# A change to a kernel

A Trainium2 kernel in raw Bass. Each change is traced through the code before it is run; then its result is given, and at the end why.

## The inputs

From the reference program:

~~~python
kernel_name = 'mk_early_fusion_d2_tok_img768_r4_c6d47e'
~~~

The reference program's inputs, by name, type and shape:

~~~text
x: float32 [32, 3, 96, 96]
txt: float32 [32, 32, 192]
L0_tok_ln_gamma: float32 [3840]
L0_tok_ln_beta: float32 [3840]
L0_tok_w: float32 [3840, 192]
L0_tok_b: float32 [192]
L0_attn_sp_w: float32 [16, 192]
L0_attn_sp_b: float32 [16]
L0_attn_in_w: float32 [576, 192]
L0_attn_in_b: float32 [576]
L0_attn_out_w: float32 [192, 192]
L0_attn_out_b: float32 [192]
L0_attn_qw: float32 []
L0_ffn_gate_weight: float32 [16, 192]
L0_ffn_Wg: float32 [16, 768, 192]
L0_ffn_Wu: float32 [16, 768, 192]
L0_ffn_Wd: float32 [16, 192, 768]
L0_ffn_Ws_g: float32 [384, 192]
L0_ffn_Ws_u: float32 [384, 192]
L0_ffn_Ws_d: float32 [192, 384]
L1_attn_W: float32 [4, 192, 192]
L1_attn_b: float32 [4, 192]
L1_attn_bn_gamma: float32 [4, 192]
L1_attn_bn_beta: float32 [4, 192]
L1_attn_bn_mean: float32 [4, 192]
L1_attn_bn_var: float32 [4, 192]
L1_ffn_P: float32 [8, 192, 16]
L1_ffn_C: float32 [8, 64, 16]
L1_ffn_W1: float32 [8, 64, 16, 32]
L1_ffn_b1: float32 [8, 64, 32]
L1_ffn_W2: float32 [8, 64, 32, 16]
L1_ffn_b2: float32 [8, 64, 16]
L1_ffn_G1: float32 [128, 64]
L1_ffn_g1b: float32 [64]
L1_ffn_G2: float32 [64, 192]
L1_ffn_g2b: float32 [192]
~~~

## The kernel

This version passes the check below. Parts that the changes do not touch are left out, as marked.

~~~python
from contextlib import ExitStack
import numpy as np
import concourse.bass as bass
from concourse import mybir
F32 = mybir.dt.float32
BF16 = mybir.dt.bfloat16
I32 = mybir.dt.int32
ALU = mybir.AluOpType
ACT = mybir.ActivationFunctionType
AX = mybir.AxisListType.X
ds = bass.ds
B, NI, NT, D = 32, 36, 32, 192
S = NI + NT
T = B * S
KD, DK = 2, 96
SL, NSL = 272, T // 272
BPS = SL // S
H, DH = 12, 16
HC = 3
# ... lines 20 to 22 left out
E, CAP, F, FS = 16, 272, 768, 384
SW = 91
ST = [SW, SW, CAP - 2 * SW]
FC, FSC = F // 128, FS // 128
SS, R, M, HH, G = 8, 16, 64, 32, 64
# ... lines 28 to 30 left out
BIG = 3.0e38
LN_EPS = 1e-5
def batches(ap):
    return ap.rearrange("p (b s) -> p b s", s=S)
def tokens_stage(nc, sb, ps, sem, dram, hT):
    with ExitStack() as st:
# ... lines 37 to 54 left out
        s_small, s_w, s_x, s_h = sem("t_small"), sem("t_w"), sem("t_x"), sem("t_h")
# ... lines 56 to 60 left out
        def _(sp):
# ... lines 62 to 67 left out
            sp.dma_start(hT[:], dram["h0"]).then_inc(s_h, 16)
# ... lines 69 to 72 left out
        def _(act):
# ... lines 74 to 77 left out
            act.wait_ge(s_h, 16)
            act.sem_inc(s_sq, 1)
            act.sem_inc(s_done, 1)
            with act.Fori(0, NPSL) as i:
                act.wait_ge(s_xc, i + 1)
                act.activation(xsq[:], xc[:], ACT.Square).then_inc(s_sq, 1)
# ... lines 84 to 86 left out
                for k in range(KD):
                    act.activation(
                        batches(hT[:, k, :])[:, ds(i * 8, 8), 0:NI],
                        tmp[:, k, :].rearrange("p (b s) -> p b s", s=NI),
                        ACT.Identity, bias=bias[:, k:k + 1]).then_inc(s_done, 1)
        @block.vector
        def _(dve):
            dve.wait_ge(s_small, 65)
            dve.wait_ge(s_w, 32)
            for k in range(5):
                if k:
                    dve.wait_ge(s_gw, NPC * k)
                for c in range(NPC):
# ... lines 100 to 102 left out
                    else:
                        dve.scalar_tensor_tensor(gw[:, c, :], w[:, c, k, :], gam[:, c, k:k + 1],
                                                 gw[:, c, :], ALU.mult, ALU.add).then_inc(s_gw, 1)
            dve.wait_ge(s_biasp, 1)
            dve.tensor_tensor(bias[:], p_bias[:], tb[:], ALU.add).then_inc(s_bias, 1)
# ... lines 108 to 124 left out
        def _(pe):
# ... lines 126 to 134 left out
            pe.sem_inc(s_out, 1)
# ... lines 136 to 153 left out
def layernorm_stage(nc, sb, ps, sem, dram, hT, xn, name, spent=None):
    with ExitStack() as st:
# ... lines 156 to 165 left out
        s_c, s_mean, s_cen, s_sq, s_var = (sem(name + x) for x in ("c", "mean", "cen", "sq", "var"))
        s_sd, s_rstd, s_spr, s_xn = (sem(name + x) for x in ("sd", "rstd", "spr", "xn"))
        block = st.enter_context(nc.Block())
        cols = [slice(j * SL, (j + 1) * SL) for j in range(NSL)]
# ... lines 170 to 182 left out
        def _(act):
            for j in range(NSL):
# ... lines 185 to 187 left out
                act.activation(sq[:, j % 2], xn[:, :, cols[j]], ACT.Square).then_inc(s_sq, 1)
# ... lines 189 to 192 left out
        def _(dve):
            for j in range(NSL):
                dve.wait_ge(s_mean, j + 1)
                dve.tensor_tensor(xn[:, :, cols[j]], hT[:, :, cols[j]],
# ... lines 197 to 200 left out
            for j in range(NSL):
                dve.wait_ge(s_spr, j + 1)
                dve.tensor_tensor(xn[:, :, cols[j]], xn[:, :, cols[j]],
# ... lines 204 to 206 left out
        def _(pe):
# ... lines 208 to 214 left out
            for j in range(NSL):
                if j >= 2:
                    pe.wait_ge(s_cen, j - 1)
                for k in range(KD):
                    mm = pe.matmul(p_mean[j % 2][:], mean_w[:], hT[:, k, cols[j]],
# ... lines 220 to 224 left out
            pe.wait_ge(s_rstd, 1)
            for j in range(NSL):
                if j >= 2:
# ... lines 228 to 234 stand in the diff
        bs = sb(st, "qs_b", [N, 3])
        row_w = sb(st, "qs_row_w", [N, 2 * NSL - 1])
        spread = sb(st, "qs_spread", [NSL, NSL, DK])
# ... lines 238 to 240 left out
        p_a = [ps(st, f"qs_p_a{j}", [N, SL]) for j in range(2)]
        p_b = [ps(st, f"qs_p_b{j}", [N, SL]) for j in range(2)]
        p_n = ps(st, "qs_p_n", [NSL, SL])
        p_s = [ps(st, f"qs_p_s{j}", [N, SL]) for j in range(2)]
        s_c, s_p, s_re, s_im, s_sq = (sem("qs_" + x) for x in ("c", "p", "re", "im", "sq"))
# ... lines 246 to 251 stand in the diff
            sp.dma_start(w[:], dram["sp_w"]).then_inc(s_c, 16)
            sp.dma_start(bs[:], dram["sp_b"]).then_inc(s_c, 16)
        @block.gpsimd
# ... lines 255 to 257 left out
            pool.memset(row_w[:, NSL - 1:NSL], 1.0).then_inc(s_c, 1)
        @block.scalar
        def _(act):
# ... lines 261 to 267 stand in the diff
                act.activation(sq[:, j % 2], p_a[j % 2][:], ACT.Square,
                               bias=bs[:, 0:1]).then_inc(s_sq, 1)
            act.wait_ge(s_n, NSL)
            act.activation(nrm[:], p_n[:], ACT.Sqrt).then_inc(s_nrm, 1)
        @block.vector
        def _(dve):
# ... lines 274 to 280 stand in the diff
            dve.wait_ge(s_inv, 1)
            dve.reciprocal(inv[:], inv[:]).then_inc(s_inv, 1)
            dve.wait_ge(s_re, NSL)
# ... lines 284 to 291 stand in the diff
            def squared_norm(j):
                pe.wait_ge(s_sq, j + 1)
                pe.matmul(p_n[:], row_w[:, NSL - 1 - j:2 * NSL - 1 - j], sq[:, j % 2],
                          start=(j == 0), stop=(j == NSL - 1)).then_inc(s_n, 1)
            pe.wait_ge(s_c, 50)
            for j in range(NSL):
# ... lines 298 to 300 left out
                for p, v in ((p_a, 0), (p_b, 1)):
                    for k in range(KD):
                        mm = pe.matmul(p[j % 2][:], w[:, k, v, :], xn[:, k, cols[j]],
# ... lines 304 to 308 left out
            pe.wait_ge(s_inv, 2)
            for j in range(NSL):
                if j >= 2:
# ... lines 312 to 318 stand in the diff
        w_qk = sb(st, "at_w_qk", [DK, KD, 2, HC, 128])
        b_qk = sb(st, "at_b_qk", [128, 2, HC])
        w_v = sb(st, "at_w_v", [DK, KD, D])
        b_v = sb(st, "at_b_v", [S, D])
        w_o = sb(st, "at_w_o", [DK, KD, D])
        b_o = sb(st, "at_b_o", [DK, KD])
        qw = sb(st, "at_qw", [128, 1])
        gate = sb(st, "at_gate", [128, 2])
# ... lines 327 to 356 stand in the diff
        p_out = p_b[0:DK, 0:KD * S].rearrange("p (k s) -> p k s", k=KD)
# ... lines 358 to 363 stand in the diff
        s_s1, s_max, s_mt, s_qm, s_s2, s_prob = n("s1"), n("max"), n("mt"), n("qm"), n("s2"), n("prob")
        s_pv, s_rden, s_ctx, s_q, s_rq, s_qout = n("pv"), n("rden"), n("ctx"), n("q"), n("rq"), n("qout")
        s_ct, s_ctxT, s_f, s_h = n("ct"), n("ctxT"), n("f"), n("h")
        block = st.enter_context(nc.Block())
        @block.sync
        def _(sp):
            for t, name in ((w_qk, "w_qk"), (b_qk, "b_qk"), (w_v, "w_v"), (b_v, "b_v"), (w_o, "w_o"),
                            (b_o, "b_o"), (qw, "qw"), (ident, "ident")):
                sp.dma_start(t[:], dram[name]).then_inc(s_c, 16)
        @block.gpsimd
        def _(pool):
            for j in range(2):
# ... lines 376 to 387 stand in the diff
                g, v, c = m // 6, m // HC % 2, m % HC
                act.wait_ge(s_proj, 12 * i + m + 1)
                act.activation(qk[g][v][:, c, :], p_proj[m % 2], ACT.Identity, bias=b_qk[:, v, c:c + 1],
                               scale=0.25 if v == 0 else 1.0).then_inc(s_qk, 1)
            def step(b, i):
                at, j = GB * i + b + 1, b % 2
                act.wait_ge(s_xt, at)
# ... lines 395 to 419 stand in the diff
            act.mul(w_o[:], w_o[:], gate[0:DK, 1:2]).then_inc(s_gate, 1)
            act.mul(b_o[:], b_o[:], gate[0:DK, 1:2]).then_inc(s_gate, 1)
            act.mul(b_qk[:, 0], b_qk[:, 0], 0.25).then_inc(s_gate, 1)
            act.wait_ge(s_gate, 7)
            with act.Fori(0, NB) as i:
                act.wait_ge(s_h, GB * i + 1)
                for m in range(12):
                    project(m, i)
                for b in range(GB):
                    step(b, i)
# ... lines 430 to 454 stand in the diff
                dve.reciprocal(rden[:], p_ctx[:, :, DH]).then_inc(s_rden, 1)
                dve.reciprocal(rq[:], p_q[:, D:D + 1]).then_inc(s_rq, 1)
                dve.wait_ge(s_rden, at)
                if b >= 2:
                    dve.wait_ge(s_ct, at - 2)
                dve.tensor_tensor(ctx[j][:].rearrange("p (h d) -> p h d", h=H), p_ctx[:, :, 0:DH],
                                  rden[:].unsqueeze(2).broadcast_to([S, H, DH]),
# ... lines 462 to 466 left out
            def add(b, i):
                at = GB * i + b + 1
                dve.wait_ge(s_f, at)
                for k in range(KD):
                    hb = hT[:, k, ds(i * GB * S + b * S, S)]
# ... lines 472 to 478 stand in the diff
            dve.sem_inc(s_gate, 1)
            dve.wait_ge(s_gate, 7)
            dve.sem_inc(s_h, 1)
# ... lines 482 to 489 stand in the diff
                normalise(GB - 1, i)
                add(GB - 1, i)
        @block.tensor
# ... lines 493 to 516 stand in the diff
                if b >= 1:
                    pe.wait_ge(s_vaug, at - 1)
                for k in range(KD):
                    mm = pe.matmul(p_vx[:, 0, :], xg[:, g, k, mine], w_v[:, k, :], start=(k == 0),
                                   stop=(k == KD - 1))
# ... lines 522 to 533 stand in the diff
                pe.wait_ge(s_max, at)
                if b >= 2:
                    pe.wait_ge(s_h, at - 1)
                for c in range(HC):
                    mm = pe.transpose(maxT[:, c, :], nmax[j][:, c].rearrange("p g e -> p (g e)"),
                                      ident[0:S, 0:S])
                mm.then_inc(s_mt, 1)
            def shifted_scores(b, i):
# ... lines 542 to 548 stand in the diff
                pe.wait_ge(s_vaug, at)
# ... lines 550 to 556 stand in the diff
                pe.wait_ge(s_xtok, at)
                pe.matmul(p_q, fexp[j][:], xtok[j][:], start=True, stop=True).then_inc(s_q, 1)
# ... lines 559 to 567 stand in the diff
                pe.wait_ge(s_qout, at)
                pe.wait_ge(s_ctxT, at)
                for k in range(KD):
                    pe.matmul(p_out[:, k, :], qout[j][:, k * DK:(k + 1) * DK], ident_w[:],
                              start=True, stop=False)
                    for kk in range(KD):
# ... lines 574 to 581 stand in the diff
                for m in range(12):
                    project(m, i)
                pe.wait_ge(s_qk, 12 * i + 12)
                for b in range(GB):
# ... lines 586 to 593 stand in the diff
                    if b >= 1:
                        finish(b - 1, i)
                weigh(GB - 1, i)
                turn(GB - 1, i)
                pe.wait_ge(s_h, GB * (i + 1))
                finish(GB - 1, i)
def route_stage(nc, sb, ps, sem, dram, xn, score, thr):
    with ExitStack() as st:
# ... lines 602 to 608 left out
        ident = sb(st, "rt_ident", [128, 128])
# ... lines 610 to 614 left out
        sg = sb(st, "rt_sg", [128, FSC, SL])
        hid = sb(st, "rt_hid", [128, FSC, SL])
        yx = sb(st, "rt_yx", [S, 2, BPS, D])
# ... lines 618 to 623 left out
        s_c, s_logit, s_score = n("const"), n("logit"), n("score")
        s_cand, s_cnt, s_tot, s_keep, s_thr = n("cand"), n("cnt"), n("tot"), n("keep"), n("thr")
        s_xs, s_gu, s_sg, s_hid, s_yxp, s_yx, s_st = (n("xs"), n("gu"), n("sg"), n("hid"), n("yxp"),
                                                      n("yx"), n("stored"))
        rows = dram["rows"].rearrange("(i q p) d -> p i q d", p=S, q=BPS)
        y = dram["y"].rearrange("(i q p) d -> p i q d", p=S, q=BPS)
        block = st.enter_context(nc.Block())
        @block.sync
        def _(sp):
            for t, name in ((w_r, "w_r"), (same, "same"), (bit_i, "bit_i"), (bit_f, "bit_f"),
                            (w_g, "ws_g"), (w_u, "ws_u"), (w_d, "ws_d"), (ident, "ident")):
                sp.dma_start(t[:], dram[name]).then_inc(s_c, 16)
            sp.sem_inc(s_st, 16)
            with sp.Fori(0, NSL) as i:
                sp.wait_ge(s_yx, BPS * (i + 1))
                sp.dma_start(y[:, ds(i, 1)].squeeze(1), yx[:, 0]).then_inc(s_st, 16)
                sp.dma_start(rows[:, ds(i, 1)].squeeze(1), yx[:, 1]).then_inc(s_st, 16)
            sp.wait_ge(s_st, 16 + 32 * NSL)
        @block.gpsimd
        def _(pool):
            pool.memset(thr[:], 0).then_inc(s_thr, 1)
            pool.sem_inc(s_yxp, BPS)
            with pool.Fori(0, NSL) as i:
                pool.wait_ge(s_yxp, BPS * (i + 1))
                pool.tensor_copy(xs[:], xn[:, :, ds(i * SL, SL)]).then_inc(s_xs, 1)
        @block.scalar
        def _(act):
            act.wait_ge(s_logit, 1)
            act.activation(score[:], p_r[:], ACT.Sigmoid).then_inc(s_score, 1)
            with act.Fori(0, NSL) as i:
                for c in range(FSC):
                    act.wait_ge(s_gu, FSC * i + c + 1)
                    act.wait_ge(s_hid, FSC * i + 1)
                    act.activation(sg[:, c, :], p_g[c % 2][:], ACT.Silu).then_inc(s_sg, 1)
                act.wait_ge(s_st, 32 * i + 16)
                for q in range(BPS):
                    act.wait_ge(s_yxp, BPS * (i + 1) + q + 1)
                    act.copy(yx[:, :, q, :], p_yx[q % 2][:]).then_inc(s_yx, 1)
        @block.vector
        def _(dve):
            dve.sem_inc(s_hid, 1)
            dve.wait_ge(s_c, 8 * 16)
            dve.wait_ge(s_score, 1)
            with dve.Fori(0, NSL) as i:
                for b in range(4):
                    at = 4 * i + b + 1
                    dve.wait_ge(s_thr, at)
                    dve.tensor_tensor(cand[:], thr[:], bit_i[:, ds(4 * i + b, 1)],
# ... lines 672 to 675 left out
                    if b < FSC:
                        dve.wait_ge(s_sg, FSC * i + b + 1)
# ... lines 678 to 685 left out
        def _(pe):
# ... lines 687 to 696 left out
            with pe.Fori(0, NSL) as i:
# ... lines 698 to 707 left out
                for q in range(BPS):
                    mine = slice(q * S, (q + 1) * S)
                    if q >= 2:
                        pe.wait_ge(s_yx, BPS * i + q - 1)
# ... lines 712 to 719 left out
def compact_stage(nc, sb, ps, sem, dram, score, thr, index, weight):
    NBT = T // S
    V = 5
    with ExitStack() as st:
        ident = sb(st, "cp_ident", [128, 128])
# ... lines 725 to 755 left out
        s_c, s_d, s_cnt, s_p1, s_sel, s_p2, s_slot, s_pT = (n("const"), n("dve"), n("cnt"), n("p1"), n("sel"),
                                                            n("p2"), n("slot"), n("pT"))
# ... lines 758 to 769 left out
        def _(dve):
            done = [0]
            def step(ins):
                done[0] += 1
                ins.then_inc(s_d, 1)
# ... lines 775 to 787 left out
            dve.tensor_tensor(sel[:], above[:], equal[:], ALU.add).then_inc(s_sel, 1)
            dve.wait_ge(s_sel, 1)
            dve.tensor_tensor_scan(run[:], ones[:], sel[:], 0.0, ALU.mult, ALU.add).then_inc(s_sel, 1)
# ... lines 791 to 794 left out
            dve.tensor_scalar(sel[:], run[:], -1.0, None, ALU.add).then_inc(s_slot, 1)
# ... lines 796 to 818 left out
            dve.sem_inc(s_use, 1)
# ... lines 820 to 860 left out
def experts_stage(nc, sb, ps, sem, dram, index, weight):
    with ExitStack() as st:
        ident = sb(st, "ex_ident", [128, 128])
        rows = sb(st, "ex_rows", [SW, E, 3, D])
        w_gu = [sb(st, f"ex_w_gu{u}", [DK, KD, 2, F]) for u in range(2)]
        w_d = [sb(st, f"ex_w_d{u}", [128, FC, D]) for u in range(2)]
        mine = [sb(st, f"ex_mine{u}", [SW, 3, D]) for u in range(2)]
        wts = [sb(st, f"ex_wts{u}", [SW, 3]) for u in range(2)]
        xT = [sb(st, f"ex_xT{u}", [DK, KD, CAP]) for u in range(2)]
        sg = sb(st, "ex_sg", [128, 2, CAP])
# ... lines 871 to 877 left out
        s_c, s_got, s_w, s_mine = n("const"), [n("got0"), n("got1")], [n("w0"), n("w1")], n("mine")
        s_xp, s_x, s_gu, s_sg, s_hid = n("xp"), n("x"), n("gu"), n("sg"), n("hid")
# ... lines 880 to 882 left out
        def _(sp):
            sp.dma_start(ident[:], dram["ident"]).then_inc(s_c, 16)
            sp.sem_inc(s_yp, 6)
            with sp.Fori(0, E // 2) as i:
                for u in range(2):
                    sp.wait_ge(s_yp, 6 * i + 3 * (u + 1))
                    sp.dma_start(w_gu[u][:], dram["we_gu"][ds(2 * i + u, 1)].squeeze(0)).then_inc(s_w[u], 16)
                    sp.dma_start(w_d[u][:], dram["we_d"][ds(2 * i + u, 1)].squeeze(0)).then_inc(s_w[u], 16)
        @block.gpsimd
        def _(pool):
            pool.wait_ge(s_blank, 1)
            for e in range(E):
                if e >= 2:
                    pool.wait_ge(s_got[e % 2], 48 * (e // 2))
                for r in range(3):
                    pool.indirect_dma_start(
                        out=rows[0:ST[r], e, r, :], out_offset=None, in_=dram["rows"],
                        in_offset=bass.IndirectOffsetOnAxis(ap=index[0:ST[r], e, r:r + 1], axis=0),
                        bounds_check=T - 1).then_inc(s_got[e % 2], 16)
            pool.sem_inc(s_yo, 2)
            for e in range(E):
                pool.wait_ge(s_y, e + 1)
                if e >= 1:
                    pool.wait_ge(s_add, 48 * e)
                    pool.sem_inc(s_yo, 1)
                for r in range(3):
                    pool.indirect_dma_start(
                        out=dram["y"], in_=yo[e % 2][0:ST[r], r, :], in_offset=None,
                        out_offset=bass.IndirectOffsetOnAxis(ap=index[0:ST[r], e, r:r + 1], axis=0),
                        bounds_check=T - 1, compute_op=ALU.add).then_inc(s_add, 16)
            pool.wait_ge(s_add, 48 * E)
        @block.scalar
        def _(act):
            act.sem_inc(s_x, 2 * KD)
            with act.Fori(0, E // 2) as i:
                def load(u):
# ... lines 919 to 921 left out
                    act.copy(mine[u][:], rows[:, ds(e, 1)].squeeze(1)).then_inc(s_mine, 1)
                    act.copy(wts[u][:], weight[:, ds(e, 1)].squeeze(1)).then_inc(s_mine, 1)
                def turn(u):
                    e = 2 * i + u
                    for k in range(KD):
                        act.wait_ge(s_xp, 3 * KD * e + 3 * (k + 1) + 1)
                        act.copy(xT[u][:, k, :], p_x[k][:]).then_inc(s_x, 1)
                load(0)
                for u in range(2):
                    e = 2 * i + u
                    turn(u)
                    for f in range(FC):
# ... lines 934 to 937 left out
                        act.activation(sg[:, f % 2, :], p_g[f % 2][:], ACT.Silu).then_inc(s_sg, 1)
        @block.vector
        def _(dve):
            dve.memset(rows[:, :, 2, :], 0.0).then_inc(s_blank, 1)
            dve.sem_inc(s_hid, 2)
            dve.sem_inc(s_free, 2)
            with dve.Fori(0, E // 2) as i:
                for u in range(2):
                    e = 2 * i + u
                    for f in range(FC):
                        dve.wait_ge(s_sg, FC * e + f + 1)
# ... lines 949 to 956 left out
                    dve.sem_inc(s_y, 1)
        @block.tensor
        def _(pe):
            pe.wait_ge(s_c, 16)
            pe.sem_inc(s_xp, 1)
            with pe.Fori(0, E // 2) as i:
                for u in range(2):
                    e = 2 * i + u
                    pe.wait_ge(s_mine, 4 * i + 2 * (u + 1))
                    for k in range(KD):
                        pe.wait_ge(s_x, KD * e + k + 3)
                        for r in range(3):
                            pe.transpose(p_x[k][:, r * SW:r * SW + ST[r]],
                                         mine[u][0:ST[r], r, k * DK:(k + 1) * DK],
                                         ident[0:ST[r], 0:ST[r]]).then_inc(s_xp, 1)
# ... lines 972 to 987 left out
def merge_stage(nc, sb, ps, sem, dram, hT):
    NBT = T // S
    with ExitStack() as st:
        ident = sb(st, "mg_ident", [128, 128])
        rows = sb(st, "mg_rows", [S, NBT, D])
        now = [sb(st, f"mg_now{j}", [S, D]) for j in range(2)]
        p_t = [ps(st, f"mg_p_t{j}", [DK, KD, S]) for j in range(2)]
        s_in, s_now, s_p, s_h = (sem("mg_" + x) for x in ("in", "now", "p", "h"))
# ... lines 996 to 1026 left out
def spikes_stage(nc, sb, ps, sem, dram, hT, xn):
    with ExitStack() as st:
# ... lines 1029 to 1047 left out
        s_c, s_sd, s_par, s_xg, s_qp, s_q, s_kvp, s_kv = (n("const"), n("sd"), n("par"), n("xg"), n("qp"),
                                                          n("q"), n("kvp"), n("kv"))
        s_ktp, s_kt, s_xap, s_xa, s_op, s_o, s_h = (n("ktp"), n("kt"), n("xap"), n("xa"), n("op"), n("o"),
# ... lines 1051 to 1117 left out
        def _(pe):
# ... lines 1119 to 1128 left out
            with pe.Fori(0, NSL) as i:
# ... lines 1130 to 1151 left out
                pe.wait_ge(s_xa, BPS * (i + 1) + 1)
# ... lines 1153 to 1160 left out
def lookup_stage(nc, sb, ps, sem, dram, xn, zmov, w1mov):
    HT = T // 2
    with ExitStack() as st:
        w_p = sb(st, "lk_w_p", [DK, KD, SS * R])
        keys = sb(st, "lk_keys", [SS * R, SS * M])
        ident = sb(st, "lk_ident", [128, 128])
# ... lines 1167 to 1186 left out
        p_s = [ps(st, f"lk_p_s{j}", [128, SS * M]) for j in range(2)]
        p_t = [ps(st, f"lk_p_t{j}", [96, SS, 128], BF16) for j in range(4)]
        n = lambda x: sem("lk_" + x)
        s_c, s_w1, s_v, s_pz, s_z, s_split = n("const"), n("w1"), n("v"), n("pz"), n("z"), n("split")
# ... lines 1191 to 1230 left out
        def _(pool):
# ... lines 1232 to 1234 left out
            pool.sem_inc(s_sp, 1)
            def work(tiles, before):
                for j, at in tiles:
                    pool.wait_ge(s_sp, at)
                    pool.tensor_copy(zt[:], z[:, ds((at - 1) * 128, 128)]).then_inc(s_zt, 1)
# ... lines 1240 to 1253 left out
        def _(act):
            for j in range(NSL):
                act.wait_ge(s_pz, j + 1)
                act.copy(z[:, j * SL:(j + 1) * SL], p_z[j % 2][:]).then_inc(s_z, 1)
            act.sem_inc(s_w, 2)
            act.sem_inc(s_tp, 2)
            act.sem_inc(s_out[0], 16)
            act.sem_inc(s_out[1], 16)
            def work(tiles, before):
                for j, at in tiles:
                    act.wait_ge(s_sp, at + 1)
                    act.wait_ge(s_w, at)
                    act.copy(sc[j][:].rearrange("p s m -> p (s m)"), p_s[j][:]).then_inc(s_sc, 1)
                for j, at in tiles:
                    act.wait_ge(s_dif, at)
                    act.activation(ex[j][:], ex[j][:], ACT.Exp).then_inc(s_ex, 1)
                for j, at in before:
                    act.wait_ge(s_tp, at + 2)
                    act.wait_ge(s_out[j], (at + 1 - j) * 8)
                    act.copy(wT[j][:, 0:SS, :], p_t[2 * j][:]).then_inc(s_ta, 1)
# ... lines 1274 to 1278 left out
                for j, at in tiles:
                    act.wait_ge(s_r0, at)
                    act.copy(wp[j][:, :, 1, :], rest[j][:]).then_inc(s_p1, 1)
            pairs(act, work)
        @block.vector
        def _(dve):
            done = [0]
            def step(ins):
                done[0] += 1
                ins.then_inc(s_v, 1)
                dve.wait_ge(s_v, done[0])
            def split(parts, x, r, s_all):
# ... lines 1291 to 1294 left out
                dve.sem_inc(s_all, 1)
# ... lines 1296 to 1303 left out
            dve.sem_inc(s_td, 2)
            def work(tiles, before):
                for j, at in tiles:
                    dve.wait_ge(s_sc, at)
                    dve.memset(gate[:, 2 * j:2 * j + 1], 0.0)
                    for s in range(SS):
                        ins = dve.max(best[j][:, s, :], sc[j][:, s, :])
                    ins.then_inc(s_rank, 1)
# ... lines 1312 to 1316 left out
                    for s in range(SS):
                        ins = dve.match_replace(marked[j][:, s, :], best[j][:, s, :], sc[j][:, s, :], -BIG)
                    ins.then_inc(s_rank, 1)
                for j, at in before:
                    dve.wait_ge(s_ta, at)
                    dve.tensor_copy(wT[j][:, SS:2 * SS, :], p_t[2 * j + 1][:]).then_inc(s_td, 1)
                for j, at in tiles:
# ... lines 1324 to 1328 left out
                    dve.tensor_reduce(den[j][:], ex[j][:], AX, ALU.add).then_inc(s_norm, 1)
# ... lines 1330 to 1336 left out
        def _(pe):
# ... lines 1338 to 1346 left out
            def work(tiles, before):
                for j, at in tiles:
                    pe.wait_ge(s_zt, at)
                    pe.wait_ge(s_w, at)
                    pe.matmul(p_s[j][:], zt[:], keys[:], start=True, stop=True).then_inc(s_sp, 1)
# ... lines 1352 to 1359 left out
def mixture_stage(nc, sb, ps, sem, dram, hT, zmov, w1mov, out):
    NC = SS * 16
    CG = 4
    with ExitStack() as st:
# ... lines 1364 to 1384 left out
        s_c, s_b, s_wt = n("const"), n("b"), [n(f"wt{s}") for s in range(SS)]
# ... lines 1386 to 1391 left out
        def _(sp):
# ... lines 1393 to 1398 left out
            with sp.Fori(1, NX) as i:
                for s in range(SS):
                    sp.wait_ge(s_quad, NC // 4 * (i - 1) + 4 * s + 6)
                    sp.dma_start(wts[:, 2 * s:2 * s + 2, :],
                                 dram["wt"][:, 2 * s:2 * s + 2, ds(i * XSTEP, XW)]).then_inc(s_wt[s], 16)
        @block.gpsimd
        def _(pool):
            pool.sem_inc(s_stored, 1)
            with pool.Fori(0, NX) as i:
                pool.wait_ge(s_res, KD * (i + 1) + 2)
                pool.dma_start(out[:, :, ds(i * XSTEP, XW)], res[:]).then_inc(s_out, 16)
                pool.wait_ge(s_out, 16 * (i + 1))
                pool.sem_inc(s_stored, 1)
        @block.scalar
        def _(act):
            act.wait_ge(s_c, 7 * 16)
            act.sem_inc(s_g, 3)
            act.sem_inc(s_gg, 1)
            with act.Fori(0, NX) as i:
                def collect(s):
                    act.wait_ge(s_quad, NC // 4 * i + 4 * s + 4 + 2)
                    act.wait_ge(s_pg, SS * i + s + 1)
                    act.copy(comb[s % 2][:], p_c[:]).then_inc(s_comb, 1)
# ... lines 1422 to 1432 left out
        def _(dve):
# ... lines 1434 to 1441 left out
            dve.sem_inc(s_hw, CG)
            dve.sem_inc(s_res, KD)
            with dve.Fori(0, NX) as i:
# ... lines 1445 to 1450 left out
                for k in range(KD):
                    dve.wait_ge(s_p2, KD * i + k + 3)
                    dve.scalar_tensor_tensor(res[:, k, :], p_res[k][0:DK, :], g2b[:, k:k + 1],
                                             hT[:, k, ds(i * XSTEP, XW)], ALU.add, ALU.add).then_inc(s_res, 1)
        @block.tensor
        def _(pe):
            pe.wait_ge(s_c, 7 * 16)
            pe.wait_ge(s_b, 6)
            pe.sem_inc(s_quad, 2)
            pe.sem_inc(s_pg, 2)
            pe.sem_inc(s_p2, KD)
            with pe.Fori(0, NX) as i:
# ... lines 1463 to 1484 left out
                def hidden(m):
                    pe.wait_ge(s_g, NC * i + m + 1)
                    pe.matmul(p_h[m % 3][:], w1mov[:, m // 16, m % 16 * 128:(m % 16 + 1) * 128],
                              zmov[:, m // 16, ds(i * XSTEP, XW)], start=True, stop=True).then_inc(s_ph, 1)
# ... lines 1489 to 1508 left out
def fusion_program(nc, dram, out):
    with ExitStack() as ctx:
        def sb(st, name, shape, dt=F32):
            return st.enter_context(nc.sbuf_tensor(name, shape, dt))
        def ps(st, name, shape, dt=F32):
            return st.enter_context(nc.psum_tensor(name, shape, dt))
# ... lines 1515 to 1519 left out
        hT = sb(ctx, "hT", [DK, KD, T])
        dram["rows"] = nc.dram_tensor("rows", (T, D), F32, kind="Internal").ap()
        dram["y"] = nc.dram_tensor("y", (T, D), F32, kind="Internal").ap()
        dram["wt"] = nc.dram_tensor("wt", (96, 2 * SS, T), BF16, kind="Internal").ap()
        halves = ctx.enter_context(ExitStack())
# ... lines 1525 to 1534 stand in the diff
            index, weight = sb(st, "index", [SW, E, 3], I32), sb(st, "weight", [SW, E, 3])
            with ExitStack() as search:
                xn = sb(search, "xn2", [DK, KD, T])
                score, thr = sb(search, "score", [128, SL]), sb(search, "thr", [128, 1], I32)
                layernorm_stage(nc, sb, ps, sem, dram, hT, xn, "ln2_")
                route_stage(nc, sb, ps, sem, dram, xn, score, thr)
                compact_stage(nc, sb, ps, sem, dram, score, thr, index, weight)
            experts_stage(nc, sb, ps, sem, dram, index, weight)
        merge_stage(nc, sb, ps, sem, dram, hT)
        with ExitStack() as st:
            xn = sb(st, "xn3", [DK, KD, T])
            layernorm_stage(nc, sb, ps, sem, dram, hT, xn, "ln3_", spent)
            spikes_stage(nc, sb, ps, sem, dram, hT, xn)
        with ExitStack() as st:
            zmov, w1mov = sb(st, "zmov", [KZ, SS, T], BF16), sb(st, "w1mov", [KZ, SS, M * HH], BF16)
            with ExitStack() as look:
                xn = sb(look, "xn4", [DK, KD, T])
                layernorm_stage(nc, sb, ps, sem, dram, hT, xn, "ln4_")
                lookup_stage(nc, sb, ps, sem, dram, xn, zmov, w1mov)
            mixture_stage(nc, sb, ps, sem, dram, hT, zmov, w1mov, out)
# ... lines 1555 to 1571 left out
def _feature_major(w):
    return np.ascontiguousarray(w.T.reshape(KD, DK, -1).transpose(1, 0, 2))
def _columns(v):
    return np.ascontiguousarray(v.reshape(KD, DK).T)
def layouts(a):
# ... lines 1577 to 1590 left out
    pl["cnt"] = np.repeat(count.reshape(NPC, PC).T[:, :, None], PC, 2)
    pl["tok_b"] = _columns(a["L0_tok_b"])
    h0 = np.zeros((D, B, S), np.float32)
    h0[:, :, NI:] = a["txt"].transpose(2, 0, 1)
    pl["h0"] = h0.reshape(KD, DK, T).transpose(1, 0, 2)
# ... lines 1596 to 1598 left out
def layer0(a, pl):
# ... lines 1600 to 1604 left out
    def heads(rows, fill):
        rest = np.zeros((H, 16) + rows.shape[1:], rows.dtype)
        rest[:, 0] = fill
        return np.concatenate([rows.reshape((H, DH) + rows.shape[1:]), rest], 1).reshape(
            (HC, 128) + rows.shape[1:])
    wq, wk = heads(w[0:D], 0), heads(w[D:2 * D], 0)
    wqk = np.stack([wq, wk]).reshape(2, HC, 128, KD, DK)
    pl["w_qk"] = wqk.transpose(4, 3, 0, 1, 2)
    pl["b_qk"] = np.stack([heads(b[0:D], 0), heads(b[D:2 * D], 1)]).transpose(2, 0, 1)
# ... lines 1614 to 1672 left out
    dram = {k[3:]: nc.dram_tensor(k, v.shape, mybir.dt.from_np(v.dtype), kind="ExternalInput").ap()
            for k, v in arrays.items()}
# ... lines 1675 to 1679 left out
~~~

## The check

Each version is built for the chip and then run in the instruction-level simulator with its race detector on. The run must end, and the outputs must be finite and agree with the reference within bounds. A version can fail by a data race, a semaphore race, a deadlock, NaN or inf, wrong values, a read of memory that it has not written, or a refusal by the build. The simulator fills memory that was never written with NaN and refuses most reads of bytes that still belong to an earlier tile. The race detector takes semaphore waits and drains, with what follows from them, as order. Queue order serves between TensorE's matmuls and transposes, except in the row-tile case below; on another engine it does not order a compute instruction's write after an earlier compute instruction's read, whatever the distance. It also counts as data races, when nothing orders them, two engines on one PSUM bank and 32-partition quadrant, reads included; two matmuls from different row tiles of one tiling mode into one bank and quadrant; and two Pool instructions in which different Q7 cores both read or both write the same 16 partitions, the cores being counted from each operand's start partition. A wait on an engine's compute instruction covers its earlier compute instructions. Most reads of SBUF or PSUM bytes last written under another tensor's name are refused, padding included.

## Change 1, to the kernel above

~~~diff
--- before.py
+++ after.py
@@ -228,7 +228,7 @@
                     pe.wait_ge(s_xn, j - 1)
                 pe.matmul(p_rstd[j % 2][:], spread[:, j, :], rstd[:],
                           start=True, stop=True).then_inc(s_spr, 1)
-def qstate_stage(nc, sb, ps, sem, dram, xn, st_re, st_im):
+def qstate_stage(nc, sb, ps, sem, dram, xn, state):
     N = 16
     with ExitStack() as st:
         w = sb(st, "qs_w", [DK, KD, 2, N])
@@ -246,6 +246,7 @@
         s_n, s_nrm, s_inv, s_spr, s_q = (sem("qs_" + x) for x in ("n", "nrm", "inv", "spr", "q"))
         block = st.enter_context(nc.Block())
         cols = [slice(j * SL, (j + 1) * SL) for j in range(NSL)]
+        mine = [slice(j * BPS, (j + 1) * BPS) for j in range(NSL)]
         @block.sync
         def _(sp):
             sp.dma_start(spread[:], dram["spread"]).then_inc(s_c, 16)
@@ -261,7 +262,7 @@
             act.wait_ge(s_c, 50)
             for j in range(NSL):
                 act.wait_ge(s_p, j + 1)
-                act.activation(st_re[:, cols[j]], p_a[j % 2][:], ACT.Identity,
+                act.activation(state[:, mine[j], 0], batches(p_a[j % 2][:]), ACT.Identity,
                                bias=bs[:, 0:1]).then_inc(s_re, 1)
                 if j >= 2:
                     act.wait_ge(s_n, j - 1)
@@ -274,7 +275,7 @@
             dve.wait_ge(s_c, 50)
             for j in range(NSL):
                 dve.wait_ge(s_p, j + 1)
-                dve.tensor_scalar(st_im[:, cols[j]], p_b[j % 2][:], bs[:, 1:2], bs[:, 2:3],
+                dve.tensor_scalar(state[:, mine[j], 1], batches(p_b[j % 2][:]), bs[:, 1:2], bs[:, 2:3],
                                   ALU.add, ALU.mult).then_inc(s_im, 1)
             dve.wait_ge(s_nrm, 1)
             dve.tensor_scalar(inv[:], nrm[:], 1e-8, None, ALU.add).then_inc(s_inv, 1)
@@ -284,8 +285,8 @@
             dve.wait_ge(s_im, NSL)
             for j in range(NSL):
                 dve.wait_ge(s_spr, j + 1)
-                for v in (st_re, st_im):
-                    dve.tensor_tensor(v[:, cols[j]], v[:, cols[j]], p_s[j % 2][:],
+                for v in range(2):
+                    dve.tensor_tensor(state[:, mine[j], v], state[:, mine[j], v], batches(p_s[j % 2][:]),
                                       ALU.mult).then_inc(s_q, 1)
         @block.tensor
         def _(pe):
@@ -312,7 +313,7 @@
                     pe.wait_ge(s_q, 2 * (j - 1))
                 pe.matmul(p_s[j % 2][:], spread[:, j, 0:N], inv[:],
                           start=True, stop=True).then_inc(s_spr, 1)
-def attention_stage(nc, sb, ps, sem, dram, hT, xn, st_re, st_im):
+def attention_stage(nc, sb, ps, sem, dram, hT, xn, state):
     GB = 2 * BPS
     NB = NSL // 2
     with ExitStack() as st:
@@ -327,30 +328,31 @@
         ident = sb(st, "at_ident", [128, 128])
         ident_w = sb(st, "at_ident_w", [S, S])
         xg = sb(st, "at_xg", [DK, 2, KD, SL])
-        sg = sb(st, "at_sg", [16, 2, SL])
+        sg = sb(st, "at_sg", [16, GB, S])
         qk = [[sb(st, f"at_qk{g}{v}", [128, HC, SL]) for v in range(2)] for g in range(2)]
         vaug = [sb(st, f"at_vaug{j}", [S, H, DH + 1]) for j in range(2)]
         xtok = [sb(st, f"at_xtok{j}", [S, D + 1]) for j in range(2)]
         fsq = sb(st, "at_fsq", [S, 2, S])
         fid = sb(st, "at_fid", [S, S])
         fexp = [sb(st, f"at_fexp{j}", [S, S]) for j in range(2)]
+        kbd = [sb(st, f"at_kbd{j}", [128, HC, 4, S]) for j in range(2)]
+        qbd = [sb(st, f"at_qbd{j}", [128, HC, 4, S]) for j in range(2)]
         nmax = [sb(st, f"at_nmax{j}", [S, HC, 4, 32]) for j in range(2)]
-        qm = [sb(st, f"at_qm{j}", [128, HC, S]) for j in range(2)]
-        prob = [sb(st, f"at_prob{j}", [S, 4, HC, S]) for j in range(2)]
+        prob = [sb(st, f"at_prob{j}", [S, HC, 4, S]) for j in range(2)]
         rden = sb(st, "at_rden", [S, H])
         ctx = [sb(st, f"at_ctx{j}", [S, D]) for j in range(2)]
         rq = sb(st, "at_rq", [S, 1])
         qout = [sb(st, f"at_qout{j}", [S, D]) for j in range(2)]
         ctxT = [sb(st, f"at_ctxT{j}", [DK, KD, S]) for j in range(2)]
-        p_s = ps(st, "at_p_s", [S, 4, 512])
+        p_s = ps(st, "at_p_s", [S, HC, 512])
         p_vx = ps(st, "at_p_vx", [S, 2, D])
         p_a = ps(st, "at_p_a", [128, 512])
         p_b = ps(st, "at_p_b", [128, 512])
+        p_t = ps(st, "at_p_t", [DK, KD, S])
         p_co = ps(st, "at_p_co", [S, 512])
-        scores = p_s[:, :, 0:HC * S].rearrange("p g (c s) -> p g c s", c=HC)
+        scores = p_s[:, :, 0:4 * S].rearrange("p c (g s) -> p c g s", g=4)
         maxT = p_b[:, 0:HC * S].rearrange("p (c s) -> p c s", c=HC)
-        overlap = p_a[0:S, 0:2 * S].rearrange("p (v s) -> p v s", v=2)
-        p_ctxT = p_a[0:DK, 0:KD * S].rearrange("p (k s) -> p k s", k=KD)
+        overlap = p_a[0:S, 0:2 * S]
         p_ctx = p_co[:, 0:H * (DH + 1)].rearrange("p (h d) -> p h d", h=H)
         p_q = p_co[:, 204:204 + D + 1]
         p_proj = [p_a[:, 0:SL], p_b[:, 0:SL]]
@@ -358,6 +360,7 @@
         n = lambda x: sem("at_" + x)
         s_c, s_gate = n("const"), n("gate")
         s_xg, s_sg = n("xg"), n("sg")
+        s_kbd, s_go = n("kbd"), n("go")
         s_proj, s_qk = n("proj"), n("qk")
         s_vaug, s_xt, s_xtok = n("vaug"), n("xt"), n("xtok")
         s_ov, s_fsq, s_fid, s_fexp = n("ov"), n("fsq"), n("fid"), n("fexp")
@@ -376,12 +379,27 @@
                 pool.memset(vaug[j][:], 1.0).then_inc(s_c, 1)
                 pool.memset(xtok[j][:], 1.0).then_inc(s_c, 1)
                 pool.memset(nmax[j][:], 0.0).then_inc(s_c, 1)
+                pool.memset(kbd[j][:], 0.0).then_inc(s_c, 1)
+                pool.memset(qbd[j][:], 0.0).then_inc(s_c, 1)
+            pool.wait_ge(s_c, 8 * 16 + 10)
             with pool.Fori(0, NB) as i:
-                pool.wait_ge(s_h, GB * i + 1)
+                pool.wait_ge(s_ov, GB * i + 1)
                 for g in range(2):
                     pool.tensor_copy(xg[:, g], xn[:, :, ds(i * 2 * SL + g * SL, SL)]).then_inc(s_xg, 1)
-                pool.tensor_copy(sg[:], st_re[:, ds(i * 2 * SL, 2 * SL)].rearrange(
-                    "p (g t) -> p g t", g=2)).then_inc(s_sg, 1)
+                pool.tensor_copy(sg[:], state[:, ds(i * GB, GB), 0, :]).then_inc(s_sg, 1)
+                pool.wait_ge(s_sg, i + 1)
+                for b in range(GB):
+                    mine = slice((b % BPS) * S, (b % BPS + 1) * S)
+                    if b % BPS == 0:
+                        pool.wait_ge(s_qk, 12 * i + 6 * (b // BPS + 1))
+                    if b >= 2:
+                        pool.wait_ge(s_s1, GB * i + b - 1)
+                    pool.sem_inc(s_go, 1)
+                    for r in range(4):
+                        rows = slice(32 * r, 32 * r + 32)
+                        ins = pool.tensor_copy(kbd[b % 2][rows, :, r, :], qk[b // BPS][1][rows, :, mine])
+                    ins.then_inc(s_kbd, 1)
+                pool.wait_ge(s_kbd, GB * (i + 1))
         @block.scalar
         def _(act):
             def project(m, i):
@@ -395,25 +413,25 @@
                 if b >= 2:
                     act.wait_ge(s_q, at - 2)
                 act.copy(xtok[j][:, 0:D], p_vx[:, 1, :]).then_inc(s_xtok, 1)
-                act.wait_ge(s_ov, at)
+                act.wait_ge(s_ov, at + 1)
                 if b >= 1:
                     act.wait_ge(s_fid, at - 1)
-                act.activation(fsq[:], overlap, ACT.Square).then_inc(s_fsq, 1)
+                act.activation(fsq[:].rearrange("p v s -> p (v s)"), overlap, ACT.Square).then_inc(s_fsq, 1)
                 if b >= 1:
                     turn(b - 1, i)
-                act.wait_ge(s_fid, at)
-                act.activation(fexp[j][:], fid[:], ACT.Exp).then_inc(s_fexp, 1)
                 act.wait_ge(s_s2, at)
                 if b >= 2:
                     act.wait_ge(s_pv, at - 2)
                 act.activation(prob[j][:], scores, ACT.Exp).then_inc(s_prob, 1)
+                act.wait_ge(s_fid, at)
+                act.activation(fexp[j][:], fid[:], ACT.Exp).then_inc(s_fexp, 1)
             def turn(b, i):
                 at, j = GB * i + b + 1, b % 2
                 act.wait_ge(s_ct, at)
                 if b >= 2:
                     act.wait_ge(s_f, at - 2)
-                act.copy(ctxT[j][:], p_ctxT).then_inc(s_ctxT, 1)
-            act.wait_ge(s_c, 8 * 16 + 6)
+                act.copy(ctxT[j][:], p_t[:]).then_inc(s_ctxT, 1)
+            act.wait_ge(s_c, 8 * 16 + 10)
             act.activation(gate[:, 0:1], qw[:], ACT.Sigmoid).then_inc(s_gate, 1)
             act.wait_ge(s_gate, 3)
             act.mul(ident_w[:], ident[0:S, 0:S], gate[0:S, 0:1]).then_inc(s_gate, 1)
@@ -430,25 +448,26 @@
                 turn(GB - 1, i)
         @block.vector
         def _(dve):
+            def maxima(b, i):
+                dve.wait_ge(s_s1, GB * i + b + 1)
+                dve.tensor_reduce(nmax[b % 2][:, :, :, DH], scores, AX, ALU.max, negate=True).then_inc(s_max, 1)
             def step(b, i):
                 at, j, g = GB * i + b + 1, b % 2, b // BPS
                 mine = slice((b % BPS) * S, (b % BPS + 1) * S)
-                dve.wait_ge(s_s1, at)
-                dve.tensor_reduce(nmax[j][:, :, :, DH].rearrange("p c g -> p g c"), scores, AX, ALU.max,
-                                  negate=True).then_inc(s_max, 1)
+                dve.wait_ge(s_mt, at)
+                if b >= 2:
+                    dve.wait_ge(s_s2, at - 2)
+                for r in range(4):
+                    rows = slice(32 * r, 32 * r + 32)
+                    ins = dve.tensor_tensor(qbd[j][rows, :, r, :], maxT[rows], qk[g][0][rows, :, mine], ALU.add)
+                ins.then_inc(s_qm, 1)
                 dve.wait_ge(s_xtok, at)
                 if b >= 2:
                     dve.wait_ge(s_pv, at - 2)
                 dve.tensor_tensor(vaug[j][:, :, 0:DH], p_vx[:, 0, :].rearrange("p (h d) -> p h d", h=H),
                                   b_v[:].rearrange("p (h d) -> p h d", h=H), ALU.add).then_inc(s_vaug, 1)
                 dve.wait_ge(s_fsq, at)
-                if b >= 1:
-                    dve.wait_ge(s_fexp, at - 1)
                 dve.tensor_tensor(fid[:], fsq[:, 0], fsq[:, 1], ALU.add).then_inc(s_fid, 1)
-                dve.wait_ge(s_mt, at)
-                if b >= 2:
-                    dve.wait_ge(s_s2, at - 2)
-                dve.tensor_tensor(qm[j][:], maxT, qk[g][0][:, :, mine], ALU.add).then_inc(s_qm, 1)
             def normalise(b, i):
                 at, j = GB * i + b + 1, b % 2
                 dve.wait_ge(s_q, at)
@@ -472,7 +491,7 @@
                     ins = dve.scalar_tensor_tensor(hb, p_out[:, k, :], b_o[:, k:k + 1], hb,
                                                    ALU.add, ALU.add)
                 ins.then_inc(s_h, 1)
-            dve.wait_ge(s_c, 8 * 16 + 6)
+            dve.wait_ge(s_c, 8 * 16 + 10)
             dve.wait_ge(s_gate, 1)
             dve.tensor_scalar(gate[:, 1:2], gate[:, 0:1], -1.0, 1.0, ALU.mult, ALU.add).then_inc(s_gate, 1)
             dve.wait_ge(s_gate, 2)
@@ -482,8 +501,10 @@
             with dve.Fori(0, NB) as i:
                 dve.wait_ge(s_qk, 12 * i + 12)
                 for b in range(GB):
+                    maxima(b, i)
                     if b >= 1:
                         normalise(b - 1, i)
+                        dve.wait_ge(s_fexp, GB * i + b)
                     step(b, i)
                     if b >= 1:
                         add(b - 1, i)
@@ -493,24 +514,26 @@
         def _(pe):
             def project(m, i):
                 g, v, c = m // 6, m // HC % 2, m % HC
+                if m == 0:
+                    pe.wait_ge(s_h, GB * i + 1)
                 if m >= 2:
                     pe.wait_ge(s_qk, 12 * i + m - 1)
                 for k in range(KD):
                     mm = pe.matmul(p_proj[m % 2], w_qk[:, k, v, c, :], xg[:, g, k, :], start=(k == 0),
                                    stop=(k == KD - 1))
                 mm.then_inc(s_proj, 1)
-            def heads(lhs, rhs, out):
+            def heads(lhs, rhs):
                 for c in range(HC):
-                    for r in range(4):
-                        mm = pe.matmul(out[:, r, c, :], lhs[32 * r:32 * r + 32, c], rhs[32 * r:32 * r + 32, c],
-                                       start=True, stop=True)
+                    mm = pe.matmul(p_s[:, c, 0:4 * S], lhs[:, c], rhs[:, c].rearrange("p g s -> p (g s)"),
+                                   start=True, stop=True)
                 return mm
             def first(b, i):
                 at, g = GB * i + b + 1, b // BPS
                 mine = slice((b % BPS) * S, (b % BPS + 1) * S)
                 if b >= 1:
                     pe.wait_ge(s_prob, at - 1)
-                heads(qk[g][0][:, :, mine], qk[g][1][:, :, mine], scores).then_inc(s_s1, 1)
+                pe.wait_ge(s_kbd, at)
+                heads(qk[g][0][:, :, mine], kbd[b % 2]).then_inc(s_s1, 1)
             def local(b, i):
                 at, g = GB * i + b + 1, b // BPS
                 mine = slice((b % BPS) * S, (b % BPS + 1) * S)
@@ -522,12 +545,10 @@
                 for k in range(KD):
                     mm = pe.transpose(p_vx[:, 1, k * DK:(k + 1) * DK], xg[:, g, k, mine], ident[0:DK, 0:DK])
                 mm.then_inc(s_xt, 1)
-                if b >= 2:
-                    pe.wait_ge(s_ctxT, at - 2)
-                for v, s in ((0, st_re), (1, st_im)):
-                    mm = pe.matmul(overlap[:, v, :], sg[:, g, mine], s[:, ds(i * GB * S + b * S, S)],
-                                   start=True, stop=True)
-                mm.then_inc(s_ov, 1)
+                if b >= 1:
+                    pe.wait_ge(s_fsq, at - 1)
+                pe.matmul(overlap, sg[:, b], state[:, ds(i * GB + b, 1)].rearrange("p b v s -> p (b v s)"),
+                          start=True, stop=True).then_inc(s_ov, 1)
             def second(b, i):
                 at, j, g = GB * i + b + 1, b % 2, b // BPS
                 mine = slice((b % BPS) * S, (b % BPS + 1) * S)
@@ -542,7 +563,7 @@
                 at, j, g = GB * i + b + 1, b % 2, b // BPS
                 mine = slice((b % BPS) * S, (b % BPS + 1) * S)
                 pe.wait_ge(s_qm, at)
-                heads(qk[g][1][:, :, mine], qm[j], scores).then_inc(s_s2, 1)
+                heads(qk[g][1][:, :, mine], qbd[j]).then_inc(s_s2, 1)
             def weigh(b, i):
                 at, j = GB * i + b + 1, b % 2
                 pe.wait_ge(s_prob, at)
@@ -550,7 +571,7 @@
                 if b >= 1:
                     pe.wait_ge(s_qout, at - 1)
                 for h in range(H):
-                    mm = pe.matmul(p_ctx[:, h, :], prob[j][:, h % 4, h // 4, :], vaug[j][:, h, :],
+                    mm = pe.matmul(p_ctx[:, h, :], prob[j][:, h // 4, h % 4, :], vaug[j][:, h, :],
                                    start=True, stop=True)
                 mm.then_inc(s_pv, 1)
                 pe.wait_ge(s_fexp, at)
@@ -559,9 +580,10 @@
             def turn(b, i):
                 at, j = GB * i + b + 1, b % 2
                 pe.wait_ge(s_ctx, at)
-                pe.wait_ge(s_fsq, at + 1 if b < GB - 1 else at)
-                for k in range(KD):
-                    mm = pe.transpose(p_ctxT[:, k, :], ctx[j][:, k * DK:(k + 1) * DK], ident[0:S, 0:S])
+                if b >= 1:
+                    pe.wait_ge(s_ctxT, at - 1)
+                for k in range(KD):
+                    mm = pe.transpose(p_t[:, k, :], ctx[j][:, k * DK:(k + 1) * DK], ident[0:S, 0:S])
                 mm.then_inc(s_ct, 1)
             def finish(b, i):
                 at, j = GB * i + b + 1, b % 2
@@ -574,8 +596,9 @@
                         mm = pe.matmul(p_out[:, k, :], w_o[:, kk, k * DK:(k + 1) * DK], ctxT[j][:, kk, :],
                                        start=False, stop=(kk == KD - 1))
                 mm.then_inc(s_f, 1)
-            pe.wait_ge(s_c, 8 * 16 + 6)
+            pe.wait_ge(s_c, 8 * 16 + 10)
             pe.wait_ge(s_gate, 7)
+            pe.sem_inc(s_ov, 1)
             with pe.Fori(0, NB) as i:
                 pe.wait_ge(s_xg, 2 * i + 2)
                 pe.wait_ge(s_sg, i + 1)
@@ -586,8 +609,8 @@
                     first(b, i)
                     if b >= 1:
                         weigh(b - 1, i)
+                    second(b, i)
                     local(b, i)
-                    second(b, i)
                     if b >= 1:
                         turn(b - 1, i)
                     shifted_scores(b, i)
@@ -1525,10 +1548,10 @@
         tokens_stage(nc, sb, ps, sem, dram, hT)
         with ExitStack() as st:
             xn = sb(st, "xn1", [DK, KD, T])
-            st_re, st_im = sb(st, "st_re", [DH, T]), sb(st, "st_im", [DH, T])
+            state = sb(st, "state", [16, B, 2, S])
             layernorm_stage(nc, sb, ps, sem, dram, hT, xn, "ln1_")
-            qstate_stage(nc, sb, ps, sem, dram, xn, st_re, st_im)
-            attention_stage(nc, sb, ps, sem, dram, hT, xn, st_re, st_im)
+            qstate_stage(nc, sb, ps, sem, dram, xn, state)
+            attention_stage(nc, sb, ps, sem, dram, hT, xn, state)
         halves.close()
         spent = range(min(ids), max(ids) + 1)
         with ExitStack() as st:
~~~

### Trace

1. Hunks in order.
- `qstate_stage` and `attention_stage` take `state` [16, 32, 2, 68] in place of `st_re`, `st_im`. The activation, `tensor_scalar` and in-place multiply go through `mine[j]` and `batches(...)`.
- Attention buffers: `sg` [16, 8, 68], new `kbd`/`qbd` (2 each, [128,3,4,68]), `qm` gone, `prob` reordered, `p_s` 3 banks, new `p_t`.
- New semaphores `s_kbd`, `s_go`; constant count 134 to 138.
- Pool: four more memsets, a wait, kbd copies in the loop, gate on `s_ov`.
- ACT: `s_ov` at+1, fexp after prob, `p_t` copied.
- DVE: `maxima` split out, four qbd adds, fexp wait moved.
- PE: `heads` uses K=128, kbd wait, one overlap matmul, new waits, `second` before `local`.

2. Constants: S=68, BPS=4, GB=8, NSL=8, NB=4. `s_c` gets 8×16 by DMA and 2×5 by memsets, so 138 is the full total and no subset meets it.

3. Does qstate write all of `state`? Slab j writes batches 4j..4j+3 for v=0 (ACT) and v=1 (DVE), each [16,4,68] from [16,272]. The multiply runs after `wait_ge(s_re, NSL)` and `s_im`; it still gives two `s_q` per slab, matching PE's `2 * (j - 1)`. One PSUM input per DVE instruction.

4. PSUM: 3 (p_s) + p_vx + p_a + p_b + p_t + p_co = 8 banks, as many as before (4+4). Each head output is 272 fp32 inside bank c. SBUF grows by 13056 B less 1632 B; hT, xn and state are 17408 B each and the printed attention tiles sum to under 64 KiB, far from the limit.

5. Values. `kbd` holds head (c,r) keys only in rows 32r.. and block r, zeros elsewhere, so stationary q [128,68] gives [query, (r,key)]. The reduce over s gives [68,3,4], stored at slot 16. The transpose puts -max in row 32r+16, where k has fill 1 and q fill 0. `qbd` adds it to q, and k times `qbd` gives [key, (r,query)]. `prob[j][:, h // 4, h % 4, :]` matches head h at c=h//4, row 32(h%4). The overlap matmul gives [68,136] = re·re, re·im, as before, squared into `fsq`.

6. Are the Pool cores ordered? Memsets use core 2 for partitions 32-47, while the kbd copy with r=1 uses core 0 there. `pool.wait_ge(s_c, 8 * 16 + 10)` separates them. xg copies span 96 partitions with cores 0-5; `wait_ge(s_sg, i + 1)` comes before the kbd copies, and `wait_ge(s_kbd, GB * (i + 1))` before the next xg copies. The four r copies use cores 0 and 1 on disjoint partitions. The Trainium skill warns that consecutive Pool instructions are no barrier between cores, and each change of mapping has its wait here.

7. kbd hazards. Read after write: `s_qk` 12i+6 for b=0 covers k of g=0 (m=3..5), and 12i+12 for b=4. Overwriting kbd[b%2] at b=2 waits `s_s1` 8i+1, which is first(0); at b=7, 8i+6, first(5). For b=0,1 of trip i, `s_ov` >= 8i+1 means local(7) of trip i-1 finished; it follows first(6) and first(7) on PE, where the skill says matmuls complete in order. The same wait frees xg and sg. PE waits `s_kbd` at; only the fourth copy increments, and that wait covers the earlier ones.

8. Could `s_ov` be met wrongly? `pe.sem_inc(s_ov, 1)` gives 1; trip 0's matmuls bring 2..9. ACT waits 8i+b+2, Pool 1, 9, 17, 25. All increments are PE's, and the first matmul needs Pool's xg, which needs the 1. `s_go` has no waiter in the printed lines.

9. p_a: project(10) is read before `s_qk` 12i+12; overlap(b) waits `s_fsq` at-1. Next project(0) waits `s_h` 8i+1: add(7), from finish(7), from ctxT(7), which lies after fsq(7) on ACT.
p_b: maxT(b) is read before `s_qm`, awaited by shifted_scores before finish(b-1). second(b+1) waits `s_h` 8i+b+1, which is add(b-1). At the end `s_h` 8(i+1) covers add(6), and `s_qm` covers maxT(7).

10. p_s: first(b) waits prob(b-1); shifted_scores waits `s_qm`, behind maxima(b) on DVE. For b=0, `s_h` covers prob(7).
p_vx: vaug waits xtok, and local waits vaug(b-1), so both readers are done.
p_t: turn(b) waits `s_ctxT` at-1; turn(0) is covered by `s_h`.

11. Removed waits. The old `s_ctxT` and turn `s_fsq` waits guarded p_a sharing, which is gone. `s_fexp` 8i+b before step(b) equals at-1, so fid is free. fsq: ACT waits `s_fid` at-1. fexp[j] and xtok[j]: ACT waits `s_q` at-2. qbd[j]: `s_s2` at-2. nmax[j]: step(b-1) waited `s_mt`, which covers second(b-2). qk rewritten by ACT in the next trip: `s_h` 8i+1 follows every PE use, every kbd copy (through first's wait) and every qbd add.

12. Deadlock, middle trip b=4.
- PE first(4) needs prob(3) and kbd(4); Pool needs `s_s1` of first(2).
- weigh(3) needs fexp(3); ACT needs fid(3), which DVE issues before add(2).
- DVE maxima(4) and normalise(3) follow.
- second(4) needs add(2), which comes before maxima(4).
- local(4) needs vaug(3) and fsq(3).
- DVE adds qbd(4) after mt(4), then needs xtok(4) from local(4); ACT does fsq(4).
- turn(3) needs ctx(3); ACT copies ctxT(3) before waiting `s_s2`.
- shifted(4) needs qm(4) only; finish(3) follows, then add(3).
No cycle.
First trip: Pool at 1, PE after `s_gate` 7, which does not need Pool's loop. Trip change: Pool needs only local(7); ACT and PE wait for add(7), whose inputs come after it without Pool. Last: the final weigh, turn and finish match normalise(7), add(7) and ACT's turn(7).

13. Legality: qbd adds take one PSUM and one SBUF input on the same quadrant; Pool copies touch SBUF only; matmul operands are SBUF, the moving ones of `heads` and the overlap matmul with 272 or 136 columns. Never-written reads: kbd and qbd are wholly memset and the rest filled by the copies and adds. The left-out part of normalise is untouched.

14. Forecast: no fault found. The riskiest new access is Pool's kbd copy, against PE's reads and against its own differently mapped copies; `wait_ge(s_s1, GB * i + b - 1)`, the `s_ov` gate, `s_sg` and the closing `s_kbd` wait close it. The version should pass.

Verdict before the run: it passes the check (chance of passing: 88 in 100).

### Result

The version passed the check.

## Why change 1 passed

A near version failed with a data race:

~~~text
PsumBankConflict: PSUM bank conflict (core 0): DVE READ(at_p_b) and the earlier PE WRITE(at_p_b) both use PSUM bank 5, partitions 0-31, and nothing orders them: the earlier instruction is PE instruction #604 and engine DVE is only synchronized with PE instructions through #600.
Prior Instruction I-1391 :  PE Matmult out=[dt.float32@at_p_b_set:[[512, 128], [1, 272]]] in=[dt.float32@at_xg_set+272:[[1088, 96], [1, 272]], dt.float32@at_w_qk_set+896:[[1536, 96], [1, 128]]] start_tensor_calc=False stop_tensor_calc=True tile_size=(128, 128) tile_position=(0, 0)  update:S[at_proj]++1
[cut]
~~~

From that version to this one:

~~~diff
--- before.py
+++ after.py
@@ -361,5 +361,5 @@
         s_c, s_gate = n("const"), n("gate")
         s_xg, s_sg = n("xg"), n("sg")
-        s_kbd = n("kbd")
+        s_kbd, s_go = n("kbd"), n("go")
         s_proj, s_qk = n("proj"), n("qk")
         s_vaug, s_xt, s_xtok = n("vaug"), n("xt"), n("xtok")
@@ -395,4 +395,5 @@
                     if b >= 2:
                         pool.wait_ge(s_s1, GB * i + b - 1)
+                    pool.sem_inc(s_go, 1)
                     for r in range(4):
                         rows = slice(32 * r, 32 * r + 32)
@@ -514,4 +515,6 @@
             def project(m, i):
                 g, v, c = m // 6, m // HC % 2, m % HC
+                if m == 0:
+                    pe.wait_ge(s_h, GB * i + 1)
                 if m >= 2:
                     pe.wait_ge(s_qk, 12 * i + m - 1)
~~~

The weakest place is the trip change on bank `p_b`. It holds `p_out`, which `add(GB - 1, i)` reads on DVE, and `p_proj[1]`, which `project(1, i + 1)` writes. In the old kernel Pool's `pool.wait_ge(s_h, GB * i + 1)` held back `xg`, and so PE. The change gates Pool on `s_ov`, reached at local(7), well before add(7). What now keeps PE back is `if m == 0: pe.wait_ge(s_h, GB * i + 1)`: one initial increment plus 8 adds per finished trip, so it passes only after add(7).

The near version lacks that wait. Its message names a PE write to `at_p_b` with `w_qk` offset 896 = 768 + 128 (k=1, v=0, c=1) and `xg` offset 272 (k=1, g=0), so the second matmul of `project(1)`. DVE is synchronized through #600. Project(0) and project(1) make four matmuls, so #600 is likely the last of `finish(7)`, and the DVE read likely `add(7)`; the message does not name it.

The deciding rule, two engines on one bank and quadrant unordered, is in the message and in the Trainium skill's PSUM page. The two `s_go` lines also differ, but no printed line waits on `s_go`; removing them alone is not run.

On a chip. No chip run of this version is shown, and a pass in the simulator leaves that open.

The trace in hindsight. Step 9 decided it: "Next project(0) waits s_h 8i+1: add(7)" is the line that separates the two versions. It is offered there for `p_a`; the `p_b` account ends with "`s_h` 8(i+1) covers add(6), and `s_qm` covers maxT(7)" and never pairs project(1) with add(7)'s read, the conflict the near run shows. Step 11 lists removed waits without Pool's moved `s_h` gate, and step 14 ranks the kbd copy as riskiest. The pass settles the kbd ordering of steps 6 and 7 and the cycle search of step 12 for the check only. Step 13 leaves `normalise`'s left-out part open as untouched, and no printed line contradicts that.

To carry over. When a producer's gate is moved to an earlier event, list every PSUM bank the consumer writes afterwards and find the wait that still orders each against the previous trip's last reader.
